# A change to a kernel

A Trainium2 kernel in raw Bass. Each change is traced through the code before it is run; then its result is given, and at the end why.

## The inputs

From the reference program:

~~~python
kernel_name = 'mk_dlrm_tower_d1_rec_r8_49f18b'
~~~

The reference program's inputs, by name, type and shape:

~~~text
r_dense_features: float32 [2048, 128]
ids: int32 [2048, 26]
tbl_0: float32 [125000, 128]
tbl_1: float32 [12500, 128]
tbl_2: float32 [1250, 128]
tbl_3: float32 [1250, 128]
tbl_4: float32 [1250, 128]
tbl_5: float32 [1000, 128]
tbl_6: float32 [1000, 128]
tbl_7: float32 [12500, 128]
tbl_8: float32 [12500, 128]
tbl_9: float32 [1250, 128]
tbl_10: float32 [12500, 128]
tbl_11: float32 [1250, 128]
tbl_12: float32 [1000, 128]
tbl_13: float32 [12500, 128]
tbl_14: float32 [1000, 128]
tbl_15: float32 [12500, 128]
tbl_16: float32 [12500, 128]
tbl_17: float32 [1250, 128]
tbl_18: float32 [12500, 128]
tbl_19: float32 [1250, 128]
tbl_20: float32 [1000, 128]
tbl_21: float32 [1000, 128]
tbl_22: float32 [1250, 128]
tbl_23: float32 [1000, 128]
tbl_24: float32 [1250, 128]
tbl_25: float32 [1250, 128]
W_top1: float32 [607, 512]
b_top1: float32 [512]
W_top2: float32 [512, 256]
b_top2: float32 [256]
W_top3: float32 [256, 1]
~~~

## The kernel

This version passes the check below.

~~~python
import concourse.bass as bass
from concourse import mybir
from contextlib import ExitStack
P = 128
def rectangles(n):
    room = -(-n * (n - 1) // 2 // P) * P
    for rows in range(n, 0, -1):
        found, j1, at = [], n, 0
        while j1 > 1:
            for r in range(min(rows, j1 - 1), 0, -1):
                rest = (j1 - r) * (j1 - r - 1) // 2
                left, step = j1 - r - 1, max(r - 1, 1)
                least = (left // step) * step * (step - 1) // 2
                if at + r * (j1 - 1) + rest + least <= room:
                    break
            found.append((j1 - r, j1, at))
            at += r * (j1 - 1)
            j1 -= r
        if at <= room:
            return found, room
    raise ValueError(n)
def dlrm_tower(nc, ids, dense, tables, w_dense, w_pairs, b1, w2, b2, w3, out):
    fp32, int32 = mybir.dt.float32, mybir.dt.int32
    ACT, ALU = mybir.ActivationFunctionType, mybir.AluOpType
    B, D = dense.shape
    F = len(tables)
    N = F + 1
    H1, H2 = w2.shape[1] * P, w2.shape[2]
    M1, M2 = H1 // P, H2 // P
    TILES = B // P
    SIDES = 2
    STEPS = TILES // SIDES
    SB = SIDES * P
    RECTANGLES, PLACES = rectangles(N)
    C = PLACES // P
    Q = 4
    GROUPS = [range(q, min(q + Q, N)) for q in range(0, N, Q)]
    NT = 3
    S = 32
    visits = [(side, q) for side in range(SIDES) for q in range(len(GROUPS))]
    per_bank = [len(range(k, len(visits), NT)) for k in range(NT)]
    def visit(side, q):
        n = side * len(GROUPS) + q
        return n % NT, n // NT
    def on_scalar(q):
        return q % 2 == 0
    ctx = ExitStack()
    with ctx:
        def sb(name, shape, dt=fp32):
            return ctx.enter_context(nc.sbuf_tensor(name, shape, dt))
        def pb(name):
            return ctx.enter_context(nc.psum_tensor(name, [P, 512], fp32))
        def sem(name):
            return ctx.enter_context(nc.semaphore(name))
        idx = [sb(f"idx{s}", [P, F], int32) for s in range(SIDES)]
        rows = [sb(f"rows{s}", [P, N, D]) for s in range(SIDES)]
        featT = [sb(f"featT{s}", [P, P * N + S]) for s in range(SIDES)]
        square = sb("square", [P, N - 1, S])
        pairs = sb("pairs", [P, PLACES])
        pairsT = sb("pairsT", [P, C, SB])
        denseT = sb("denseT", [P, SB])
        hid1 = sb("hid1", [P, M1, SB])
        hid2 = sb("hid2", [P, M2, SB])
        y_row = sb("y_row", [1, B])
        ident = sb("ident", [P, P])
        wd_parts = sb("wd_parts", [P, 2, H1])
        wd = sb("wd", [P, H1])
        wp = sb("wp", [P, C, H1])
        w2s = sb("w2s", [P, M1, H2])
        w3s = sb("w3s", [P, M2])
        b1s = sb("b1s", [P, M1])
        b2s = sb("b2s", [P, M2])
        bankT = [pb(f"bankT{k}") for k in range(NT)]
        gram = ctx.enter_context(nc.psum_tensor("gram", [P, S, S], fp32))
        bankZ = pb("bankZ")
        bankH = [pb(f"bankH{k}") for k in range(2)]
        idx_loaded = [sem(f"idx_loaded{s}") for s in range(SIDES)]
        gathers_begun = sem("gathers_begun")
        dense_loaded = [sem(f"dense_loaded{s}") for s in range(SIDES)]
        rows_loaded = [[sem(f"rows_loaded{s}_{q}") for q in range(len(GROUPS))] for s in range(SIDES)]
        rows_used = [sem(f"rows_used{s}") for s in range(SIDES)]
        bankT_full = [sem(f"bankT_full{k}") for k in range(NT)]
        bankT_free = [sem(f"bankT_free{k}") for k in range(NT)]
        ident_zero = sem("ident_zero")
        ident_ready = sem("ident_ready")
        slack_ready = sem("slack_ready")
        weights_loaded = sem("weights_loaded")
        dense_parts_loaded = sem("dense_parts_loaded")
        wd_ready = sem("wd_ready")
        gram_full = sem("gram_full")
        square_ready = sem("square_ready")
        pairs_ready = sem("pairs_ready")
        bankZ_full = sem("bankZ_full")
        pairsT_ready = sem("pairsT_ready")
        bankH_full = [sem(f"bankH_full{k}") for k in range(2)]
        hid1_ready = sem("hid1_ready")
        hid2_ready = sem("hid2_ready")
        y_taken = sem("y_taken")
        y_stored = sem("y_stored")
        ids_t = ids.rearrange("(t p) f -> t p f", p=P)
        dense_t = dense.rearrange("(t p) d -> t p d", p=P)
        block = ctx.enter_context(nc.Block())
        def by_sample(side):
            return featT[side][:, 0:P * N].rearrange("p (b n) -> p b n", n=N)
        @block.sync
        def _(sp):
            with sp.Fori(0, STEPS) as i:
                for side in range(SIDES):
                    sp.wait_ge(rows_used[side], i + 1)
                    t = i * SIDES + side
                    sp.dma_start(idx[side][:, :], ids_t[bass.ds(t, 1), :, :].rearrange("a p f -> p (a f)"))\
                      .then_inc(idx_loaded[side], 16)
                    sp.dma_start(rows[side][:, 0, :], dense_t[bass.ds(t, 1), :, :].rearrange("a p d -> p (a d)"))\
                      .then_inc(dense_loaded[side], 16)
            sp.wait_ge(y_taken, STEPS + 1)
            sp.dma_start(out.rearrange("b a -> a b"), y_row[:, :]).then_inc(y_stored, 16)
            sp.wait_ge(y_stored, 16)
        @block.gpsimd
        def _(pool):
            nc.gpsimd.memset(ident[:, :], 0.0).then_inc(ident_zero, 1)
            pool.wait_ge(ident_zero, 1)
            nc.gpsimd.affine_select(out=ident[:, :], in_=ident[:, :], compare_op=ALU.not_equal, fill=1.0,
                                    base=0, pattern=[[-1, P]], channel_multiplier=1).then_inc(ident_ready, 1)
            with pool.Fori(0, STEPS) as i:
                for side in range(SIDES):
                    pool.wait_ge(idx_loaded[side], i * 16 + 16)
                    nc.gpsimd.sem_inc(gathers_begun, 1)
                    for q, group in enumerate(GROUPS):
                        for slot in group:
                            if slot:
                                f = slot - 1
                                nc.gpsimd.indirect_dma_start(
                                    rows[side][:, slot, :], None, tables[f][:, :],
                                    bass.IndirectOffsetOnAxis(ap=idx[side][:, f:f + 1], axis=0),
                                ).then_inc(rows_loaded[side][q], 16)
        @block.tensor
        def _(pe):
            for side in range(SIDES):
                nc.tensor.sem_inc(rows_used[side], 1)
            pe.wait_ge(ident_ready, 1)
            pe.wait_ge(slack_ready, SIDES)
            pe.wait_ge(weights_loaded, 5 * 16)
            pe.wait_ge(wd_ready, 1)
            def transpose_group(i, side, q):
                k, before = visit(side, q)
                gathered = len([slot for slot in GROUPS[q] if slot])
                pe.wait_ge(rows_loaded[side][q], (i + 1) * (16 * gathered))
                if q == 0:
                    pe.wait_ge(dense_loaded[side], (i + 1) * 16)
                pe.wait_ge(bankT_free[k], i * per_bank[k] + before + 1)
                for n, slot in enumerate(GROUPS[q]):
                    last = nc.tensor.transpose(bankT[k][:, n * P:(n + 1) * P], rows[side][:, slot, :], ident[:, :])
                last.then_inc(bankT_full[k], 1)
            def products(i, side):
                for k in range(NT):
                    of_bank = [n for n, (s, _) in enumerate(visits) if s <= side and n % NT == k]
                    pe.wait_ge(bankT_free[k], i * per_bank[k] + len(of_bank) + 1)
                x = featT[side]
                for g in range(S):
                    for a in range(P // S):
                        at = (a * S + g) * N
                        last = nc.tensor.matmul(gram[a * S:(a + 1) * S, g, 0:N - 1], x[:, at:at + S],
                                                x[:, at + 1:at + N], start=True, stop=True)
                        if g == a == 0:
                            last.then_inc(rows_used[side], 1)
                last.then_inc(gram_full, 1)
            def transpose_pairs(i, side):
                pe.wait_ge(pairs_ready, i * SIDES + side + 1)
                if side:
                    pe.wait_ge(pairsT_ready, i * SIDES + side)
                for c in range(C):
                    last = nc.tensor.transpose(bankZ[:, c * P:(c + 1) * P], pairs[:, c * P:(c + 1) * P], ident[:, :])
                last.then_inc(bankZ_full, 1)
            def layer1(i, half):
                for m in (2 * half, 2 * half + 1):
                    o = bankH[half][:, (m % 2) * SB:(m % 2 + 1) * SB]
                    w = slice(m * P, (m + 1) * P)
                    nc.tensor.matmul(o, wd[:, w], denseT[:, :], start=True, stop=False)
                    for c in range(C):
                        last = nc.tensor.matmul(o, wp[:, c, w], pairsT[:, c, :], start=False, stop=c == C - 1)
                last.then_inc(bankH_full[half], 1)
            with pe.Fori(0, STEPS) as i:
                for q in range(len(GROUPS)):
                    transpose_group(i, 0, q)
                products(i, 0)
                transpose_group(i, 1, 0)
                transpose_group(i, 1, 1)
                transpose_pairs(i, 0)
                for q in range(2, len(GROUPS)):
                    transpose_group(i, 1, q)
                products(i, 1)
                transpose_pairs(i, 1)
                pe.wait_ge(pairsT_ready, i * SIDES + SIDES)
                layer1(i, 0)
                pe.wait_ge(y_taken, i + 1)
                layer1(i, 1)
                pe.wait_ge(hid1_ready, i * 2 + 2)
                for m in range(M2):
                    for c in range(M1):
                        last = nc.tensor.matmul(bankH[0][:, m * SB:(m + 1) * SB], w2s[:, c, m * P:(m + 1) * P],
                                                hid1[:, c, :], start=c == 0, stop=c == M1 - 1)
                last.then_inc(bankH_full[0], 1)
                pe.wait_ge(hid2_ready, i + 1)
                for c in range(M2):
                    last = nc.tensor.matmul(bankH[1][0:1, 0:SB], w3s[:, c:c + 1], hid2[:, c, :],
                                            start=c == 0, stop=c == M2 - 1)
                last.then_inc(bankH_full[1], 1)
        def copy_out(i, eng, copy, side, q):
            k, before = visit(side, q)
            eng.wait_ge(bankT_full[k], i * per_bank[k] + before + 1)
            group = GROUPS[q]
            src = bankT[k][:, 0:len(group) * P].rearrange("p (n b) -> p n b", b=P)
            dst = by_sample(side)[:, :, group[0]:group[-1] + 1].rearrange("p b n -> p n b")
            copy(dst, src).then_inc(bankT_free[k], 1)
        @block.scalar
        def _(act):
            nc.scalar.sem_inc(y_taken, 1)
            act.dma_start(wd_parts[:, :, :], w_dense).then_inc(dense_parts_loaded, 16)
            for dst, src in ((wp[:, :, :], w_pairs), (w2s[:, :, :], w2), (w3s[:, :], w3),
                             (b1s[:, :], b1), (b2s[:, :], b2)):
                act.dma_start(dst, src).then_inc(weights_loaded, 16)
            act.wait_ge(weights_loaded, 5 * 16)
            def pairs_out(i, side):
                act.wait_ge(bankZ_full, i * SIDES + side + 1)
                nc.scalar.copy(pairsT[:, :, side * P:(side + 1) * P],
                               bankZ[:, 0:C * P].rearrange("p (c b) -> p c b", b=P)).then_inc(pairsT_ready, 1)
            with act.Fori(0, STEPS) as i:
                for side in range(SIDES):
                    for q in range(len(GROUPS)):
                        if on_scalar(q):
                            if q == 0:
                                k, before = visit(side, q)
                                act.wait_ge(bankT_full[k], i * per_bank[k] + before + 1)
                                nc.scalar.copy(denseT[:, side * P:(side + 1) * P], bankT[k][:, 0:P])
                            copy_out(i, act, nc.scalar.copy, side, q)
                        if side == 1 and q == 1:
                            pairs_out(i, 0)
                pairs_out(i, 1)
                for half in range(2):
                    act.wait_ge(bankH_full[half], i * 2 + 1)
                    for m in (2 * half, 2 * half + 1):
                        last = nc.scalar.activation(hid1[:, m, :], bankH[half][:, (m % 2) * SB:(m % 2 + 1) * SB],
                                                    ACT.Relu, bias=b1s[:, m:m + 1])
                    last.then_inc(hid1_ready, 1)
                act.wait_ge(bankH_full[0], i * 2 + 2)
                for m in range(M2):
                    last = nc.scalar.activation(hid2[:, m, :], bankH[0][:, m * SB:(m + 1) * SB],
                                                ACT.Relu, bias=b2s[:, m:m + 1])
                last.then_inc(hid2_ready, 1)
                act.wait_ge(bankH_full[1], i * 2 + 2)
                nc.scalar.copy(y_row[:, bass.ds(i * SB, SB)], bankH[1][0:1, 0:SB]).then_inc(y_taken, 1)
        @block.vector
        def _(dve):
            for k in range(NT):
                nc.vector.sem_inc(bankT_free[k], 1)
            for side in range(SIDES):
                nc.vector.memset(featT[side][:, P * N:P * N + S], 0.0).then_inc(slack_ready, 1)
            dve.wait_ge(dense_parts_loaded, 16)
            nc.vector.tensor_tensor(wd[:, :], wd_parts[:, 0, :], wd_parts[:, 1, :], ALU.add).then_inc(wd_ready, 1)
            with dve.Fori(0, STEPS) as i:
                for side in range(SIDES):
                    for q in range(len(GROUPS)):
                        if not on_scalar(q):
                            copy_out(i, dve, nc.vector.tensor_copy, side, q)
                    dve.wait_ge(gram_full, i * SIDES + side + 1)
                    nc.vector.transpose(square[:, :, :], gram[:, :, 0:N - 1].rearrange("p g j -> p j g"))\
                      .then_inc(square_ready, 1)
                    dve.wait_ge(square_ready, i * SIDES + side + 1)
                    for j0, j1, at in RECTANGLES:
                        width = j1 - 1
                        last = nc.vector.tensor_copy(
                            pairs[:, at:at + (j1 - j0) * width].rearrange("p (j i) -> p j i", i=width),
                            square[:, j0 - 1:j1 - 1, 0:width])
                    last.then_inc(pairs_ready, 1)
_TABLES = [f"tbl_{f}" for f in range(26)]
def kernel(**inputs):
    import numpy as _np
    import concourse.bacc as _bacc
    from concourse import mybir as _mybir
    from concourse.bass_utils import run_bass_kernel_spmd as _run
    dense, ids = _np.asarray(inputs["r_dense_features"]), _np.asarray(inputs["ids"])
    w1, w2, w3 = (_np.asarray(inputs[n]) for n in ("W_top1", "W_top2", "W_top3"))
    d, n, h1, h2 = dense.shape[1], ids.shape[1] + 1, w1.shape[1], w2.shape[1]
    found, places = rectangles(n)
    w_pairs = _np.zeros((places, h1), w1.dtype)
    row = {}
    for i in range(n):
        for j in range(i + 1, n):
            row[i, j] = d + len(row)
    for j0, j1, at in found:
        for j in range(j0, j1):
            for i in range(j):
                w_pairs[at + (j - j0) * (j1 - 1) + i] = w1[row[i, j]]
    w_pairs = w_pairs.reshape(-1, P, h1).transpose(1, 0, 2)
    w_dense = _np.stack([w1[0:d], w1[d + len(row):]], axis=1)
    arrays = {
        "ids": ids, "dense": dense, **{t: _np.asarray(inputs[t]) for t in _TABLES},
        "w_dense": w_dense, "w_pairs": w_pairs,
        "b1": _np.asarray(inputs["b_top1"]).reshape(-1, P).T,
        "w2": w2.reshape(-1, P, h2).transpose(1, 0, 2),
        "b2": _np.asarray(inputs["b_top2"]).reshape(-1, P).T,
        "w3": w3.reshape(-1, P).T,
    }
    nc = _bacc.Bacc("TRN2", target_bir_lowering=False, num_devices=1)
    given = {k: _np.ascontiguousarray(a) for k, a in arrays.items()}
    ap = {k: nc.dram_tensor(f"in_{k}", a.shape, _mybir.dt.from_np(a.dtype), kind="ExternalInput").ap()
          for k, a in given.items()}
    out = nc.dram_tensor("out_y", (dense.shape[0], 1), _mybir.dt.float32, kind="ExternalOutput").ap()
    dlrm_tower(nc, ap["ids"], ap["dense"], [ap[t] for t in _TABLES], ap["w_dense"], ap["w_pairs"],
               ap["b1"], ap["w2"], ap["b2"], ap["w3"], out)
    r = _run(nc, [{f"in_{k}": a for k, a in given.items()}], core_ids=[0])
    return r.results[0]["out_y"]
~~~

## The check

Each version is built for the chip and then run in the instruction-level simulator with its race detector on. The run must end, and the outputs must be finite and agree with the reference within bounds. A version can fail by a data race, a semaphore race, a deadlock, NaN or inf, wrong values, a read of memory that it has not written, or a refusal by the build. The simulator fills memory that was never written with NaN and refuses most reads of bytes that still belong to an earlier tile.

## Change 1, to the kernel above

~~~diff
--- before.py
+++ after.py
@@ -19,12 +19,15 @@
         if at <= room:
             return found, room
     raise ValueError(n)
-def dlrm_tower(nc, ids, dense, tables, w_dense, w_pairs, b1, w2, b2, w3, out):
-    fp32, int32 = mybir.dt.float32, mybir.dt.int32
+def chunk_rows(n_rows):
+    return max(r for r in range(1, P + 1) if n_rows % r == 0)
+def dlrm_tower(nc, cold_ids, hot_ids, dense, cold, hot, w_dense, w_pairs, b1, w2, b2, w3, out):
+    fp32, fp32r, int32 = mybir.dt.float32, mybir.dt.float32r, mybir.dt.int32
     ACT, ALU = mybir.ActivationFunctionType, mybir.AluOpType
     B, D = dense.shape
-    F = len(tables)
-    N = F + 1
+    HOT = len(hot)
+    N = 1 + len(cold) + HOT
+    NC = 1 + len(cold)
     H1, H2 = w2.shape[1] * P, w2.shape[2]
     M1, M2 = H1 // P, H2 // P
     TILES = B // P
@@ -34,14 +37,24 @@
     RECTANGLES, PLACES = rectangles(N)
     C = PLACES // P
     Q = 4
-    GROUPS = [range(q, min(q + Q, N)) for q in range(0, N, Q)]
+    GROUPS = [range(q, min(q + Q, NC)) for q in range(0, NC, Q)]
+    S = 32
+    R = chunk_rows(hot[0].shape[0])
+    CH = [t.shape[0] // R for t in hot]
+    assert all(t.shape[0] % R == 0 for t in hot)
+    OH = 3
+    PER_VISIT = 512 // SB
+    LOTS = [range(h, min(h + PER_VISIT, HOT)) for h in range(0, HOT, PER_VISIT)]
     NT = 3
-    S = 32
-    visits = [(side, q) for side in range(SIDES) for q in range(len(GROUPS))]
-    per_bank = [len(range(k, len(visits), NT)) for k in range(NT)]
-    def visit(side, q):
-        n = side * len(GROUPS) + q
-        return n % NT, n // NT
+    VISITS = [("T", side, q) for side in range(SIDES) for q in range(len(GROUPS))] \
+        + [("hot", 0, m) for m in range(len(LOTS))]
+    per_step = [len(range(k, len(VISITS), NT)) for k in range(NT)]
+    before_loop = [0] * NT
+    for n in range(len(VISITS) - len(LOTS), len(VISITS)):
+        before_loop[n % NT] += 1
+    def visit(i, what, side, q):
+        n = VISITS.index((what, side, q))
+        return n % NT, i * per_step[n % NT] + (before_loop[n % NT] + n // NT)
     def on_scalar(q):
         return q % 2 == 0
     ctx = ExitStack()
@@ -52,20 +65,27 @@
             return ctx.enter_context(nc.psum_tensor(name, [P, 512], fp32))
         def sem(name):
             return ctx.enter_context(nc.semaphore(name))
-        idx = [sb(f"idx{s}", [P, F], int32) for s in range(SIDES)]
-        rows = [sb(f"rows{s}", [P, N, D]) for s in range(SIDES)]
+        idx = [sb(f"idx{s}", [P, NC - 1], int32) for s in range(SIDES)]
+        rows = [sb(f"rows{s}", [P, NC, D]) for s in range(SIDES)]
         featT = [sb(f"featT{s}", [P, P * N + S]) for s in range(SIDES)]
         square = sb("square", [P, N - 1, S])
         pairs = sb("pairs", [P, PLACES])
-        pairsT = sb("pairsT", [P, C, SB])
-        denseT = sb("denseT", [P, SB])
+        pairsT = [sb(f"pairsT_{x}", [P, C, SB], fp32r) for x in ("high", "low")]
+        denseT = [sb(f"denseT_{x}", [P, SB], fp32r) for x in ("high", "low")]
         hid1 = sb("hid1", [P, M1, SB])
         hid2 = sb("hid2", [P, M2, SB])
-        y_row = sb("y_row", [1, B])
+        y_row = sb("y_row", [1, SB])
         ident = sb("ident", [P, P])
-        wd_parts = sb("wd_parts", [P, 2, H1])
-        wd = sb("wd", [P, H1])
-        wp = sb("wp", [P, C, H1])
+        row_no_int = sb("row_no_int", [P, max(CH)], int32)
+        row_no = sb("row_no", [P, max(CH)])
+        ids_wide = sb("ids_wide", [P, HOT, SB], int32)
+        onehot = [sb(f"onehot{o}", [P, max(CH), SB], fp32r) for o in range(OH)]
+        table = [[sb(f"table{h}_{x}", [P, CH[h], D], fp32r) for x in ("high", "low")] for h in range(HOT)]
+        wd = [sb(f"wd_{x}", [P, H1], fp32r) for x in ("high", "low")]
+        wp = [sb(f"wp_{x}", [P, C, H1], fp32r) for x in ("high", "low")]
+        STAGE = max(2 * H1, max(CH) * D)
+        stage = [sb(f"stage{s}", [P, STAGE]) for s in range(2)]
+        wd_sum = sb("wd_sum", [P, H1])
         w2s = sb("w2s", [P, M1, H2])
         w3s = sb("w3s", [P, M2])
         b1s = sb("b1s", [P, M1])
@@ -83,41 +103,83 @@
         bankT_free = [sem(f"bankT_free{k}") for k in range(NT)]
         ident_zero = sem("ident_zero")
         ident_ready = sem("ident_ready")
+        row_no_counted = sem("row_no_counted")
+        row_no_ready = sem("row_no_ready")
         slack_ready = sem("slack_ready")
-        weights_loaded = sem("weights_loaded")
-        dense_parts_loaded = sem("dense_parts_loaded")
-        wd_ready = sem("wd_ready")
+        small_loaded = sem("small_loaded")
+        staged = [sem(f"staged{s}") for s in range(2)]
+        stage_used = [sem(f"stage_used{s}") for s in range(2)]
+        wd_summed = sem("wd_summed")
+        high_ready = sem("high_ready")
+        split_ready = sem("split_ready")
+        ids_wide_loaded = sem("ids_wide_loaded")
+        onehot_ready = sem("onehot_ready")
+        onehot_used = sem("onehot_used")
         gram_full = sem("gram_full")
         square_ready = sem("square_ready")
         pairs_ready = sem("pairs_ready")
         bankZ_full = sem("bankZ_full")
+        pairsT_high_ready = sem("pairsT_high_ready")
         pairsT_ready = sem("pairsT_ready")
+        denseT_ready = sem("denseT_ready")
         bankH_full = [sem(f"bankH_full{k}") for k in range(2)]
         hid1_ready = sem("hid1_ready")
         hid2_ready = sem("hid2_ready")
         y_taken = sem("y_taken")
         y_stored = sem("y_stored")
-        ids_t = ids.rearrange("(t p) f -> t p f", p=P)
+        ids_t = cold_ids.rearrange("(t p) f -> t p f", p=P)
         dense_t = dense.rearrange("(t p) d -> t p d", p=P)
+        out_t = out.rearrange("(i b) a -> i (a b)", b=SB)
+        def staged_view(n, parts, width):
+            return stage[n % 2][0:parts, 0:width]
+        SPLITS = []
+        for h in range(HOT):
+            SPLITS.append((hot[h].rearrange("(c p) d -> p c d", p=R),
+                           staged_view(len(SPLITS), R, CH[h] * D).rearrange("p (c d) -> p c d", d=D),
+                           [table[h][x][0:R, :, :] for x in range(2)]))
+        TABLES_SPLIT = len(SPLITS)
+        for c in range(0, C, 2):
+            m = min(2, C - c)
+            SPLITS.append((w_pairs[:, c:c + m, :],
+                           staged_view(len(SPLITS), P, m * H1).rearrange("p (c h) -> p c h", h=H1),
+                           [wp[x][:, c:c + m, :] for x in range(2)]))
+        DENSE_STAGE = len(SPLITS)
+        dense_parts = stage[DENSE_STAGE % 2][:, 0:2 * H1].rearrange("p (a h) -> p a h", a=2)
         block = ctx.enter_context(nc.Block())
         def by_sample(side):
             return featT[side][:, 0:P * N].rearrange("p (b n) -> p b n", n=N)
+        def wait(eng, semaphore, value):
+            if not isinstance(value, int) or value > 0:
+                eng.wait_ge(semaphore, value)
         @block.sync
         def _(sp):
-            with sp.Fori(0, STEPS) as i:
+            def load_tile(i, side):
+                t = i * SIDES + side
+                sp.dma_start(idx[side][:, :], ids_t[bass.ds(t, 1), :, :].rearrange("a p f -> p (a f)"))\
+                  .then_inc(idx_loaded[side], 16)
+                sp.dma_start(rows[side][:, 0, :], dense_t[bass.ds(t, 1), :, :].rearrange("a p d -> p (a d)"))\
+                  .then_inc(dense_loaded[side], 16)
+            def load_ids_wide(i):
+                sp.dma_start(ids_wide[:, :, :], hot_ids[:, bass.ds(i * SB, SB)].partition_broadcast(P))\
+                  .then_inc(ids_wide_loaded, 16)
+            load_tile(0, 0)
+            load_tile(0, 1)
+            load_ids_wide(0)
+            with sp.Fori(0, STEPS - 1) as i:
+                sp.wait_ge(onehot_ready, (i + 1) * HOT)
+                load_ids_wide(i + 1)
                 for side in range(SIDES):
                     sp.wait_ge(rows_used[side], i + 1)
-                    t = i * SIDES + side
-                    sp.dma_start(idx[side][:, :], ids_t[bass.ds(t, 1), :, :].rearrange("a p f -> p (a f)"))\
-                      .then_inc(idx_loaded[side], 16)
-                    sp.dma_start(rows[side][:, 0, :], dense_t[bass.ds(t, 1), :, :].rearrange("a p d -> p (a d)"))\
-                      .then_inc(dense_loaded[side], 16)
+                    load_tile(i + 1, side)
+                sp.wait_ge(y_taken, i + 2)
+                sp.dma_start(out_t[bass.ds(i, 1), :], y_row[:, :]).then_inc(y_stored, 16)
             sp.wait_ge(y_taken, STEPS + 1)
-            sp.dma_start(out.rearrange("b a -> a b"), y_row[:, :]).then_inc(y_stored, 16)
-            sp.wait_ge(y_stored, 16)
+            sp.dma_start(out_t[STEPS - 1:STEPS, :], y_row[:, :]).then_inc(y_stored, 16)
+            sp.wait_ge(y_stored, STEPS * 16)
         @block.gpsimd
         def _(pool):
             nc.gpsimd.memset(ident[:, :], 0.0).then_inc(ident_zero, 1)
+            nc.gpsimd.iota(row_no_int[:, :], [[R, max(CH)]], base=0, channel_multiplier=1).then_inc(row_no_counted, 1)
             pool.wait_ge(ident_zero, 1)
             nc.gpsimd.affine_select(out=ident[:, :], in_=ident[:, :], compare_op=ALU.not_equal, fill=1.0,
                                     base=0, pattern=[[-1, P]], channel_multiplier=1).then_inc(ident_ready, 1)
@@ -130,31 +192,37 @@
                             if slot:
                                 f = slot - 1
                                 nc.gpsimd.indirect_dma_start(
-                                    rows[side][:, slot, :], None, tables[f][:, :],
+                                    rows[side][:, slot, :], None, cold[f][:, :],
                                     bass.IndirectOffsetOnAxis(ap=idx[side][:, f:f + 1], axis=0),
                                 ).then_inc(rows_loaded[side][q], 16)
         @block.tensor
         def _(pe):
-            for side in range(SIDES):
-                nc.tensor.sem_inc(rows_used[side], 1)
-            pe.wait_ge(ident_ready, 1)
-            pe.wait_ge(slack_ready, SIDES)
-            pe.wait_ge(weights_loaded, 5 * 16)
-            pe.wait_ge(wd_ready, 1)
+            def hot_rows(i, m):
+                k, before = visit(i, "hot", 0, m)
+                wait(pe, bankT_free[k], before)
+                for h in LOTS[m]:
+                    pe.wait_ge(onehot_ready, (i + 1) * HOT + (h + 1))
+                    o = bankT[k][:, (h - LOTS[m][0]) * SB:(h - LOTS[m][0] + 1) * SB]
+                    hot1 = onehot[h % OH]
+                    for c in range(CH[h]):
+                        for x in range(2):
+                            last = nc.tensor.matmul(o, table[h][x][0:R, c, :], hot1[0:R, c, :],
+                                                    start=c == x == 0, stop=c == CH[h] - 1 and x == 1)
+                    last.then_inc(onehot_used, 1)
             def transpose_group(i, side, q):
-                k, before = visit(side, q)
+                k, before = visit(i, "T", side, q)
                 gathered = len([slot for slot in GROUPS[q] if slot])
-                pe.wait_ge(rows_loaded[side][q], (i + 1) * (16 * gathered))
+                pe.wait_ge(rows_loaded[side][q], i * (16 * gathered) + 16 * gathered)
                 if q == 0:
-                    pe.wait_ge(dense_loaded[side], (i + 1) * 16)
-                pe.wait_ge(bankT_free[k], i * per_bank[k] + before + 1)
+                    pe.wait_ge(dense_loaded[side], i * 16 + 16)
+                wait(pe, bankT_free[k], before)
                 for n, slot in enumerate(GROUPS[q]):
                     last = nc.tensor.transpose(bankT[k][:, n * P:(n + 1) * P], rows[side][:, slot, :], ident[:, :])
                 last.then_inc(bankT_full[k], 1)
             def products(i, side):
+                upto = VISITS.index(("T", side, len(GROUPS) - 1))
                 for k in range(NT):
-                    of_bank = [n for n, (s, _) in enumerate(visits) if s <= side and n % NT == k]
-                    pe.wait_ge(bankT_free[k], i * per_bank[k] + len(of_bank) + 1)
+                    pe.wait_ge(bankT_free[k], i * per_step[k] + (before_loop[k] + len(range(k, upto + 1, NT))))
                 x = featT[side]
                 for g in range(S):
                     for a in range(P // S):
@@ -165,7 +233,7 @@
                             last.then_inc(rows_used[side], 1)
                 last.then_inc(gram_full, 1)
             def transpose_pairs(i, side):
-                pe.wait_ge(pairs_ready, i * SIDES + side + 1)
+                pe.wait_ge(pairs_ready, i * SIDES + (side + 1))
                 if side:
                     pe.wait_ge(pairsT_ready, i * SIDES + side)
                 for c in range(C):
@@ -175,11 +243,31 @@
                 for m in (2 * half, 2 * half + 1):
                     o = bankH[half][:, (m % 2) * SB:(m % 2 + 1) * SB]
                     w = slice(m * P, (m + 1) * P)
-                    nc.tensor.matmul(o, wd[:, w], denseT[:, :], start=True, stop=False)
-                    for c in range(C):
-                        last = nc.tensor.matmul(o, wp[:, c, w], pairsT[:, c, :], start=False, stop=c == C - 1)
+                    blocks = [([wd[x][:, w] for x in range(2)], [denseT[x][:, :] for x in range(2)])]
+                    blocks += [([wp[x][:, c, w] for x in range(2)], [pairsT[x][:, c, :] for x in range(2)])
+                               for c in range(C)]
+                    for n, (weight, value) in enumerate(blocks):
+                        nc.tensor.matmul(o, weight[0], value[0], start=n == 0, stop=False)
+                        nc.tensor.matmul(o, weight[0], value[1], start=False, stop=False)
+                        last = nc.tensor.matmul(o, weight[1], value[0], start=False, stop=n == C)
                 last.then_inc(bankH_full[half], 1)
-            with pe.Fori(0, STEPS) as i:
+            def layer2(i):
+                pe.wait_ge(hid1_ready, i * 2 + 2)
+                for m in range(M2):
+                    for c in range(M1):
+                        last = nc.tensor.matmul(bankH[0][:, m * SB:(m + 1) * SB], w2s[:, c, m * P:(m + 1) * P],
+                                                hid1[:, c, :], start=c == 0, stop=c == M1 - 1)
+                last.then_inc(bankH_full[0], 1)
+            def layer3(i):
+                pe.wait_ge(hid2_ready, i + 1)
+                for c in range(M2):
+                    last = nc.tensor.matmul(bankH[1][0:1, 0:SB], w3s[:, c:c + 1], hid2[:, c, :],
+                                            start=c == 0, stop=c == M2 - 1)
+                last.then_inc(bankH_full[1], 1)
+            def step(i, with_hot):
+                def fill(m):
+                    if with_hot and m < len(LOTS):
+                        hot_rows(i, m)
                 for q in range(len(GROUPS)):
                     transpose_group(i, 0, q)
                 products(i, 0)
@@ -189,98 +277,190 @@
                 for q in range(2, len(GROUPS)):
                     transpose_group(i, 1, q)
                 products(i, 1)
+                fill(0)
                 transpose_pairs(i, 1)
+                fill(1)
+                pe.wait_ge(denseT_ready, i * SIDES + SIDES)
                 pe.wait_ge(pairsT_ready, i * SIDES + SIDES)
                 layer1(i, 0)
                 pe.wait_ge(y_taken, i + 1)
                 layer1(i, 1)
-                pe.wait_ge(hid1_ready, i * 2 + 2)
-                for m in range(M2):
-                    for c in range(M1):
-                        last = nc.tensor.matmul(bankH[0][:, m * SB:(m + 1) * SB], w2s[:, c, m * P:(m + 1) * P],
-                                                hid1[:, c, :], start=c == 0, stop=c == M1 - 1)
-                last.then_inc(bankH_full[0], 1)
-                pe.wait_ge(hid2_ready, i + 1)
-                for c in range(M2):
-                    last = nc.tensor.matmul(bankH[1][0:1, 0:SB], w3s[:, c:c + 1], hid2[:, c, :],
-                                            start=c == 0, stop=c == M2 - 1)
-                last.then_inc(bankH_full[1], 1)
-        def copy_out(i, eng, copy, side, q):
-            k, before = visit(side, q)
-            eng.wait_ge(bankT_full[k], i * per_bank[k] + before + 1)
+                fill(2)
+                layer2(i)
+                for m in range(3, len(LOTS)):
+                    fill(m)
+                layer3(i)
+            for side in range(SIDES):
+                pe.wait_ge(slack_ready, side + 1)
+            pe.wait_ge(split_ready, TABLES_SPLIT)
+            for m in range(len(LOTS)):
+                hot_rows(-1, m)
+            pe.wait_ge(ident_ready, 1)
+            pe.wait_ge(split_ready, len(SPLITS) + 1)
+            pe.wait_ge(small_loaded, 4 * 16)
+            with pe.Fori(0, STEPS - 1) as i:
+                step(i, True)
+            step(STEPS - 1, False)
+        def copy_group(i, eng, copy, side, q):
+            k, before = visit(i, "T", side, q)
+            eng.wait_ge(bankT_full[k], before + 1)
             group = GROUPS[q]
             src = bankT[k][:, 0:len(group) * P].rearrange("p (n b) -> p n b", b=P)
+            if q == 0:
+                copy(denseT[0][:, side * P:(side + 1) * P], src[:, 0, :])
             dst = by_sample(side)[:, :, group[0]:group[-1] + 1].rearrange("p b n -> p n b")
             copy(dst, src).then_inc(bankT_free[k], 1)
         @block.scalar
         def _(act):
             nc.scalar.sem_inc(y_taken, 1)
-            act.dma_start(wd_parts[:, :, :], w_dense).then_inc(dense_parts_loaded, 16)
-            for dst, src in ((wp[:, :, :], w_pairs), (w2s[:, :, :], w2), (w3s[:, :], w3),
-                             (b1s[:, :], b1), (b2s[:, :], b2)):
-                act.dma_start(dst, src).then_inc(weights_loaded, 16)
-            act.wait_ge(weights_loaded, 5 * 16)
-            def pairs_out(i, side):
-                act.wait_ge(bankZ_full, i * SIDES + side + 1)
-                nc.scalar.copy(pairsT[:, :, side * P:(side + 1) * P],
-                               bankZ[:, 0:C * P].rearrange("p (c b) -> p c b", b=P)).then_inc(pairsT_ready, 1)
-            with act.Fori(0, STEPS) as i:
+            for dst, src in ((w2s[:, :, :], w2), (w3s[:, :], w3), (b1s[:, :], b1), (b2s[:, :], b2)):
+                act.dma_start(dst, src).then_inc(small_loaded, 16)
+            for n in range(DENSE_STAGE + 1):
+                wait(act, stage_used[n % 2], n // 2)
+                view, src = (SPLITS[n][1], SPLITS[n][0]) if n < DENSE_STAGE else (dense_parts, w_dense)
+                act.dma_start(view, src).then_inc(staged[n % 2], 16)
+            def copy_hot(i, m):
+                k, before = visit(i, "hot", 0, m)
+                act.wait_ge(bankT_full[k], before + 1)
+                lot, first = LOTS[m], NC + LOTS[m][0]
+                src = bankT[k][:, 0:len(lot) * SB].rearrange("p (n s b) -> p n s b", s=SIDES, b=P)
+                for side in range(SIDES):
+                    last = nc.scalar.copy(by_sample(side)[:, :, first:first + len(lot)].rearrange("p b n -> p n b"),
+                                          src[:, :, side, :])
+                last.then_inc(bankT_free[k], 1)
+            def pairs_high(i, side):
+                act.wait_ge(bankZ_full, i * SIDES + (side + 1))
+                nc.scalar.copy(pairsT[0][:, :, side * P:(side + 1) * P],
+                               bankZ[:, 0:C * P].rearrange("p (c b) -> p c b", b=P)).then_inc(pairsT_high_ready, 1)
+            def hidden1(i, half):
+                act.wait_ge(bankH_full[half], i * 2 + 1)
+                for m in (2 * half, 2 * half + 1):
+                    last = nc.scalar.activation(hid1[:, m, :], bankH[half][:, (m % 2) * SB:(m % 2 + 1) * SB],
+                                                ACT.Relu, bias=b1s[:, m:m + 1])
+                last.then_inc(hid1_ready, 1)
+            def step(i, with_hot):
+                def fill(m):
+                    if with_hot and m < len(LOTS):
+                        copy_hot(i, m)
                 for side in range(SIDES):
                     for q in range(len(GROUPS)):
                         if on_scalar(q):
-                            if q == 0:
-                                k, before = visit(side, q)
-                                act.wait_ge(bankT_full[k], i * per_bank[k] + before + 1)
-                                nc.scalar.copy(denseT[:, side * P:(side + 1) * P], bankT[k][:, 0:P])
-                            copy_out(i, act, nc.scalar.copy, side, q)
+                            copy_group(i, act, nc.scalar.copy, side, q)
                         if side == 1 and q == 1:
-                            pairs_out(i, 0)
-                pairs_out(i, 1)
-                for half in range(2):
-                    act.wait_ge(bankH_full[half], i * 2 + 1)
-                    for m in (2 * half, 2 * half + 1):
-                        last = nc.scalar.activation(hid1[:, m, :], bankH[half][:, (m % 2) * SB:(m % 2 + 1) * SB],
-                                                    ACT.Relu, bias=b1s[:, m:m + 1])
-                    last.then_inc(hid1_ready, 1)
+                            pairs_high(i, 0)
+                fill(0)
+                pairs_high(i, 1)
+                fill(1)
+                hidden1(i, 0)
+                hidden1(i, 1)
+                fill(2)
                 act.wait_ge(bankH_full[0], i * 2 + 2)
                 for m in range(M2):
                     last = nc.scalar.activation(hid2[:, m, :], bankH[0][:, m * SB:(m + 1) * SB],
                                                 ACT.Relu, bias=b2s[:, m:m + 1])
                 last.then_inc(hid2_ready, 1)
+                for m in range(3, len(LOTS)):
+                    fill(m)
                 act.wait_ge(bankH_full[1], i * 2 + 2)
-                nc.scalar.copy(y_row[:, bass.ds(i * SB, SB)], bankH[1][0:1, 0:SB]).then_inc(y_taken, 1)
+                wait(act, y_stored, i * 16)
+                nc.scalar.copy(y_row[:, :], bankH[1][0:1, 0:SB]).then_inc(y_taken, 1)
+            for m in range(len(LOTS)):
+                copy_hot(-1, m)
+            act.wait_ge(small_loaded, 4 * 16)
+            with act.Fori(0, STEPS - 1) as i:
+                step(i, True)
+            step(STEPS - 1, False)
         @block.vector
         def _(dve):
-            for k in range(NT):
-                nc.vector.sem_inc(bankT_free[k], 1)
-            for side in range(SIDES):
-                nc.vector.memset(featT[side][:, P * N:P * N + S], 0.0).then_inc(slack_ready, 1)
-            dve.wait_ge(dense_parts_loaded, 16)
-            nc.vector.tensor_tensor(wd[:, :], wd_parts[:, 0, :], wd_parts[:, 1, :], ALU.add).then_inc(wd_ready, 1)
-            with dve.Fori(0, STEPS) as i:
+            def split(n, source, parts):
+                nc.vector.tensor_copy(parts[0], source).then_inc(high_ready, 1)
+                dve.wait_ge(high_ready, n + 1)
+                return nc.vector.tensor_tensor(parts[1], source, parts[0].bitcast(fp32), ALU.subtract)
+            def onehots(i, h):
+                if h == 0:
+                    dve.wait_ge(ids_wide_loaded, i * 16 + 32)
+                wait(dve, onehot_used, (i + 1) * HOT + (h - OH + 1))
+                for c in range(CH[h]):
+                    last = nc.vector.tensor_scalar(onehot[h % OH][0:R, c, :], ids_wide[0:R, h, :],
+                                                   row_no[0:R, c:c + 1], None, ALU.is_equal)
+                last.then_inc(onehot_ready, 1)
+            def dense_low(i, side):
+                k, before = visit(i, "T", side, 0)
+                dve.wait_ge(bankT_free[k], before + 1)
+                mine = slice(side * P, (side + 1) * P)
+                nc.vector.tensor_tensor(denseT[1][:, mine], by_sample(side)[:, :, 0],
+                                        denseT[0][:, mine].bitcast(fp32), ALU.subtract).then_inc(denseT_ready, 1)
+            def triangle(i, side):
+                dve.wait_ge(gram_full, i * SIDES + (side + 1))
+                nc.vector.transpose(square[:, :, :], gram[:, :, 0:N - 1].rearrange("p g j -> p j g"))\
+                  .then_inc(square_ready, 1)
+                dve.wait_ge(square_ready, i * SIDES + (side + 1))
+                for j0, j1, at in RECTANGLES:
+                    width = j1 - 1
+                    last = nc.vector.tensor_copy(
+                        pairs[:, at:at + (j1 - j0) * width].rearrange("p (j i) -> p j i", i=width),
+                        square[:, j0 - 1:j1 - 1, 0:width])
+                last.then_inc(pairs_ready, 1)
+            def pairs_low(i, side):
+                dve.wait_ge(pairsT_high_ready, i * SIDES + (side + 1))
+                mine = slice(side * P, (side + 1) * P)
+                nc.vector.tensor_tensor(pairsT[1][:, :, mine], bankZ[:, 0:C * P].rearrange("p (c b) -> p c b", b=P),
+                                        pairsT[0][:, :, mine].bitcast(fp32), ALU.subtract).then_inc(pairsT_ready, 1)
+            def step(i, with_hot):
+                def make(h):
+                    if with_hot and h < HOT:
+                        onehots(i, h)
                 for side in range(SIDES):
+                    dense_low(i, side)
                     for q in range(len(GROUPS)):
                         if not on_scalar(q):
-                            copy_out(i, dve, nc.vector.tensor_copy, side, q)
-                    dve.wait_ge(gram_full, i * SIDES + side + 1)
-                    nc.vector.transpose(square[:, :, :], gram[:, :, 0:N - 1].rearrange("p g j -> p j g"))\
-                      .then_inc(square_ready, 1)
-                    dve.wait_ge(square_ready, i * SIDES + side + 1)
-                    for j0, j1, at in RECTANGLES:
-                        width = j1 - 1
-                        last = nc.vector.tensor_copy(
-                            pairs[:, at:at + (j1 - j0) * width].rearrange("p (j i) -> p j i", i=width),
-                            square[:, j0 - 1:j1 - 1, 0:width])
-                    last.then_inc(pairs_ready, 1)
-_TABLES = [f"tbl_{f}" for f in range(26)]
+                            copy_group(i, dve, nc.vector.tensor_copy, side, q)
+                        if side == 1 and q == 1:
+                            pairs_low(i, 0)
+                    if side == 1:
+                        for h in range(OH):
+                            make(h)
+                    triangle(i, side)
+                make(OH)
+                pairs_low(i, 1)
+                for h in range(OH + 1, HOT):
+                    make(h)
+            for side in range(SIDES):
+                nc.vector.sem_inc(rows_used[side], 1)
+                nc.vector.memset(featT[side][:, P * N:P * N + S], 0.0).then_inc(slack_ready, 1)
+            dve.wait_ge(row_no_counted, 1)
+            nc.vector.tensor_copy(row_no[:, :], row_no_int[:, :]).then_inc(row_no_ready, 1)
+            for n, (_, view, parts) in enumerate(SPLITS):
+                dve.wait_ge(staged[n % 2], (n // 2 + 1) * 16)
+                last = split(n, view, parts)
+                if n + 2 <= DENSE_STAGE:
+                    last.then_inc(stage_used[n % 2], 1)
+                nc.vector.sem_inc(split_ready, 1)
+            dve.wait_ge(staged[DENSE_STAGE % 2], (DENSE_STAGE // 2 + 1) * 16)
+            nc.vector.tensor_tensor(wd_sum[:, :], dense_parts[:, 0, :], dense_parts[:, 1, :], ALU.add)\
+              .then_inc(wd_summed, 1)
+            dve.wait_ge(wd_summed, 1)
+            split(DENSE_STAGE, wd_sum[:, :], [wd[x][:, :] for x in range(2)]).then_inc(split_ready, 1)
+            dve.wait_ge(row_no_ready, 1)
+            for h in range(HOT):
+                onehots(-1, h)
+            with dve.Fori(0, STEPS - 1) as i:
+                step(i, True)
+            step(STEPS - 1, False)
+N_TABLES = 26
+N_HOT = 7
 def kernel(**inputs):
     import numpy as _np
     import concourse.bacc as _bacc
     from concourse import mybir as _mybir
     from concourse.bass_utils import run_bass_kernel_spmd as _run
     dense, ids = _np.asarray(inputs["r_dense_features"]), _np.asarray(inputs["ids"])
+    tables = [_np.asarray(inputs[f"tbl_{f}"]) for f in range(N_TABLES)]
     w1, w2, w3 = (_np.asarray(inputs[n]) for n in ("W_top1", "W_top2", "W_top3"))
-    d, n, h1, h2 = dense.shape[1], ids.shape[1] + 1, w1.shape[1], w2.shape[1]
+    d, n, h1, h2 = dense.shape[1], N_TABLES + 1, w1.shape[1], w2.shape[1]
+    by_size = sorted(range(N_TABLES), key=lambda f: len(tables[f]))
+    hot, cold = sorted(by_size[:N_HOT]), sorted(by_size[N_HOT:])
+    feature = [0] + [1 + f for f in cold + hot]
     found, places = rectangles(n)
     w_pairs = _np.zeros((places, h1), w1.dtype)
     row = {}
@@ -290,11 +470,13 @@
     for j0, j1, at in found:
         for j in range(j0, j1):
             for i in range(j):
-                w_pairs[at + (j - j0) * (j1 - 1) + i] = w1[row[i, j]]
+                pair = tuple(sorted((feature[i], feature[j])))
+                w_pairs[at + (j - j0) * (j1 - 1) + i] = w1[row[pair]]
     w_pairs = w_pairs.reshape(-1, P, h1).transpose(1, 0, 2)
     w_dense = _np.stack([w1[0:d], w1[d + len(row):]], axis=1)
     arrays = {
-        "ids": ids, "dense": dense, **{t: _np.asarray(inputs[t]) for t in _TABLES},
+        "cold_ids": ids[:, cold], "hot_ids": ids[:, hot].T, "dense": dense,
+        **{f"tbl_{f}": tables[f] for f in range(N_TABLES)},
         "w_dense": w_dense, "w_pairs": w_pairs,
         "b1": _np.asarray(inputs["b_top1"]).reshape(-1, P).T,
         "w2": w2.reshape(-1, P, h2).transpose(1, 0, 2),
@@ -306,7 +488,8 @@
     ap = {k: nc.dram_tensor(f"in_{k}", a.shape, _mybir.dt.from_np(a.dtype), kind="ExternalInput").ap()
           for k, a in given.items()}
     out = nc.dram_tensor("out_y", (dense.shape[0], 1), _mybir.dt.float32, kind="ExternalOutput").ap()
-    dlrm_tower(nc, ap["ids"], ap["dense"], [ap[t] for t in _TABLES], ap["w_dense"], ap["w_pairs"],
+    dlrm_tower(nc, ap["cold_ids"], ap["hot_ids"], ap["dense"], [ap[f"tbl_{f}"] for f in cold],
+               [ap[f"tbl_{f}"] for f in hot], ap["w_dense"], ap["w_pairs"],
                ap["b1"], ap["w2"], ap["b2"], ap["w3"], out)
     r = _run(nc, [{f"in_{k}": a for k, a in given.items()}], core_ids=[0])
     return r.results[0]["out_y"]
~~~

### Trace

1. The hunks in order.
 - Signature: `cold_ids`, `hot_ids`, `cold`, `hot`, `NC`, `chunk_rows`.
 - Counts: `GROUPS` over `NC`, `LOTS`, `VISITS`, `per_step`, `before_loop`, and a new `visit`.
 - Buffers: fp32r halves of `pairsT`, `denseT`, `wd`, `wp`, `table`; `onehot`, `ids_wide`, `stage`, `row_no`; a shorter `y_row`.
 - Semaphores: `staged`, `stage_used`, `high_ready`, `split_ready`, `onehot_ready`, `onehot_used` and others.
 - Sync: tile 0 is loaded ahead of the loop, which then loads tile i + 1; the output is stored per step.
 - Pool: an `iota`; gathers only from `cold`.
 - Tensor: `hot_rows`, three-product `layer1`, `step`; the `rows_used` credit leaves this engine.
 - Scalar: staging loads, `copy_hot`, `pairs_high`.
 - Vector: the `bankT_free` credit goes, a `rows_used` credit comes in; splits, one-hots, low halves.
 - Host: tables sorted by size, feature permutation.

2. Numbers. HOT = 7, NC = 20, GROUPS = 5, SB = 256, PER_VISIT = 2 and LOTS = 4 (2, 2, 2, 1 tables). VISITS has 10 + 4 = 14 entries. Bank 0 holds n = 0, 3, 6, 9, 12 (5), bank 1 holds 1, 4, 7, 10, 13 (5), bank 2 holds 2, 5, 8, 11 (4). Hot visits n = 10..13 fall on banks 1, 2, 0, 1, so `before_loop` = [1, 2, 1].

3. Prologue visits, i = -1: n = 10 gives bank 1, -5 + 2 + 3 = 0; n = 11 gives bank 2, -4 + 1 + 3 = 0; n = 12 gives bank 0, -5 + 1 + 4 = 0; n = 13 gives bank 1, -5 + 2 + 4 = 1. Step 0, n = 0 gives bank 0, 1. The removed `bankT_free` credit fits these counts, since a first visit waits for 0 and `wait` skips it.

4. Staging. PLACES = 384, C = 3, so SPLITS = 7 + 2 = 9 and DENSE_STAGE = 9. Load n waits `stage_used[n % 2]` for n // 2; n = 2 needs 1, given by split 0's second operation. `if n + 2 <= DENSE_STAGE` covers n = 0..7, and load 9 needs 4 on slot 1, from splits 1, 3, 5, 7. One load per slot is in flight, so `staged` cannot be met by a mixture.

5. `nc.vector.sem_inc(split_ready, 1)` is a standalone increment after the low half. Can Tensor read the low half of `table` too soon? The Trainium skill's PSUM page warns that an increment on a sequencer instruction is no completion signal. Each hot matmul also waits `onehot_ready` for h + 1, though, which is attached to a compare that follows all splits on VectorE, whose queue that page calls strict FIFO. That later wait closes the table reads; the final weight split carries its own increment.

6. One-hots, prologue: `ids_wide_loaded` is awaited at -16 + 32 = 16. h = 3 waits `onehot_used` 1, h = 4 waits 2, h = 5 waits 3, h = 6 waits 4. Lot 0 gives 2 and lot 1 gives 4, neither needing a free bank. So `onehot_ready` reaches 7 after lots 0 and 1.

7. Full banks for hot visits. `copy_hot(-1, 0)` waits `bankT_full[1]` for 0 + 1 = 1. Who increments it? `transpose_group` has `last.then_inc(bankT_full[k], 1)`. `hot_rows` has only `last.then_inc(onehot_used, 1)`, inside its loop over h, and nothing after the loop. Tensor runs lots 0, 1, 2, then lot 3 waits `bankT_free[1]` for 1, which only `copy_hot(-1, 0)` can give. Scalar waits on Tensor and Tensor on Scalar: these two queues never advance. This is a hang, but other queues run on until it is noticed.

8. `rows_used`. Before the change, tile i waited for i + 1, with a credit of 1 paying for tile 0. Now `load_tile(0, 0)` and `load_tile(0, 1)` have no wait, and the loop's `sp.wait_ge(rows_used[side], i + 1)` guards tile i + 1. Trip 0 therefore needs one real use of tile 0. But `nc.vector.sem_inc(rows_used[side], 1)` still supplies a credit, as VectorE's opening work. At i = 0 the wait for 1 is met with no transpose or product run. At a middle trip i = 3 it would need four uses and accept three; at the last trip the shortfall is again one.

9. Does something else hold the load back? Before it, Sync waits only `onehot_ready` for 7, and step 6 shows that arriving despite the hang of step 7. One-hot work touches neither `idx` nor `rows`. So `load_tile(1, 0)` is issued: it writes `idx[0]` and `rows[0][:, 0, :]`, both written by tile 0's loads. Sync waits on neither `idx_loaded` nor `dense_loaded`.

10. The readers are unordered. Pool gathers tile 0 through `idx[0]`, and no Pool or Tensor signal stands between those gathers and the new write. Once `idx_loaded[0]` reaches 32, Pool gathers tile 1 into the same `rows[0]` slots, with no wait on `rows_loaded` or on a transpose. Tensor has not transposed tile 0 then; it is at lot 3. So the write to `idx` conflicts with earlier reads, and the new gathers into `rows` with earlier writes, that nothing orders.

11. A side effect: `idx_loaded[0]` can now reach 32 before Tensor has used tile 0. That is born of the same overwrite; the write itself comes before its increment.

12. Remaining places. In a split, the second operation waits `high_ready` on the first. `pairs_low` waits `pairsT_high_ready`, ordering Vector's `bankZ` read after Scalar's. `dense_low` waits `bankT_free`, after the copy of `featT`. `y_row` is guarded by `y_stored` at i * 16 and `y_taken` at i + 2. The fp32r operands come from engine writes, with both matmul sides fp32r; the Trainium skill does not say more about that pairing.

13. Weighing. Two faults are certain: the missing full signal for hot visits, and the extra `rows_used` credit. The hang shows only when no queue can move. The unguarded load is released as soon as seven one-hots exist, and it hits `idx` and `rows` while the other queues still run. The forecast is a data race met first, with a deadlock behind it as the main alternative.

Verdict before the run: it fails with a data race (chance of passing: 2 in 100).

### Result

The version failed with a data race.

~~~text
RaceCondition: Single-core race (core 0)
WRITE(idx0) without proper synchronization with prior op READ(idx0) that updates rows_loaded0_0 to 16, but this WRITE only waited on rows_loaded0_0 >= 0. The current op is SDMA packets on HWDGE queue of SP (qSPDynamicHW) engines 0,1,2,3,4,5,6,7,8,9,10,11,12,13,14,15 (#6 on engine 0).
Prior Instruction I-132 :  PL DMACopy out=[dt.float32@rows0_set+128:[[2560, 128], [1, 128]]] in=[dt.float32@in_tbl_0_set:[[128, 125000], [1, 128]], dt.int32@idx0_set:[[19, 128], [1, 1]], R[Pool_last_index_130]] queue=qPoolDynamic mode=Copy oob_is_err=True cce_op=AluOpType.bypass single_packet=False ant_dge_precooked=False  update:S[rows_loaded0_0]+=16
Current Instruction I-79 :  SP DMACopy out=[dt.int32@idx0_set:[[19, 128], [1, 19]], R64[SP_bcreg0_lo:SP_bcreg0_hi]] in=[dt.int32@in_cold_ids_set:R[SP_tmp_77][[19, 128], [1, 19]], R64[SP_bcreg0_lo:SP_bcreg0_hi]] queue=qSPDynamicHW mode=Copy oob_is_err=True cce_op=AluOpType.bypass single_packet=False ant_dge_precooked=True  update:S[idx_loaded0]+=16
~~~

## Trying a fix

Steps 8 and 10 hold. I-79 is `load_tile` rewriting `idx0`; I-132 is the slot 1 gather, whose `rows_loaded0_0` that write never awaits because VectorE's credit pays for `rows_used`. Step 7's missing full signal is mended too: hot copies wait `onehot_used`, and `bankT_full` counts only transpose visits.

~~~diff
--- before.py
+++ after.py
@@ -304,5 +304,6 @@
         def copy_group(i, eng, copy, side, q):
             k, before = visit(i, "T", side, q)
-            eng.wait_ge(bankT_full[k], before + 1)
+            eng.wait_ge(bankT_full[k], i * len(range(k, len(VISITS) - len(LOTS), NT))
+                        + ((side * len(GROUPS) + q) // NT + 1))
             group = GROUPS[q]
             src = bankT[k][:, 0:len(group) * P].rearrange("p (n b) -> p n b", b=P)
@@ -322,5 +323,5 @@
             def copy_hot(i, m):
                 k, before = visit(i, "hot", 0, m)
-                act.wait_ge(bankT_full[k], before + 1)
+                act.wait_ge(onehot_used, (i + 1) * HOT + (LOTS[m][-1] + 1))
                 lot, first = LOTS[m], NC + LOTS[m][0]
                 src = bankT[k][:, 0:len(lot) * SB].rearrange("p (n s b) -> p n s b", s=SIDES, b=P)
@@ -427,5 +428,4 @@
                     make(h)
             for side in range(SIDES):
-                nc.vector.sem_inc(rows_used[side], 1)
                 nc.vector.memset(featT[side][:, P * N:P * N + S], 0.0).then_inc(slack_ready, 1)
             dve.wait_ge(row_no_counted, 1)
~~~

Without the credit, loading tile i + 1 needs the first product of tile i, which follows the transposes and their gathers. Prologue hot copies wait for 2, 4, 6 and 7 uses, all attached to matmuls; transpose visits number 4, 3 and 3 per bank and step. The counts close. The remaining risk is a later fault never reached before, chiefly the standalone `split_ready` increments, the `float32r` operands or the accuracy of the split. Chance of passing: 77 in 100.

The patched version passed the check.

The run confirms both repairs together; neither was tested alone, and the patched version was not run on a chip. The fault is cured: the load of tile i + 1 now waits for a real product of tile i, and hot copies wait for matmul completions. Nothing that the change set out to do is given up. The standalone `split_ready` increments stay and passed.

## Why change 1 failed

The rule comes from the Trainium skill's DMA page and the code: a DMA that writes bytes which an earlier DMA in another queue reads or writes needs a wait that follows that DMA's completion. Here the gather that reads `idx[0]` is on Pool's queue and the load that rewrites it is on Sync's, so no queue orders them. In the starting kernel the credit was sound, because tile i itself waited for i + 1.

The rule for step 7 is that a wait needs an increment somewhere for each visit it counts.

A chip would be exposed to the early load too: gathers can take tile 1's ids.

The trace in hindsight. The forecast was right: a data race came first. Step 8 decided it, with the surplus credit; step 10 names the reported pair, Pool's gathers through `idx[0]` against the new load. Both hold.

The result settles step 9's question for that read: nothing held the load back.

The hang of step 7 follows from the code but was not run to its end. The patched version does not have it: `copy_hot` waits on `onehot_used`, which `hot_rows` does increment, and `copy_group` counts only transpose visits for `bankT_full`.

Step 5's standalone `split_ready` increment is still in the patched version, which passed, as that step's reading of the later `onehot_ready` wait allows.

To carry over. When a change hoists the first load out of a loop so that the loop loads tile i + 1, check that the opening credit on the buffer-free semaphore went with it, by asking which real use meets the first wait.
